# A change to a kernel

A Trainium2 kernel in raw Bass. Each change is traced through the code before it is run; then its result is given, and at the end why.

## The inputs

From the reference program:

~~~python
kernel_name = 'mk_decoder_preln_d2_seqx_r8_54b733'
~~~

The reference program's inputs, by name, type and shape:

~~~text
x: float32 [64, 64, 128]
ctx_1024: float32 [64, 64, 128]
mask_1x1xSxS2_bk0: bool [1, 1, 64, 64]
L0_attn_w_dw: float32 [128, 3]
L0_attn_w_pw: float32 [128, 128]
L0_attn_w_qkv: float32 [384, 128]
L0_attn_w_o: float32 [128, 128]
L0_attn_w_gate: float32 [128, 128]
L0_attn_b_gate: float32 [128]
L0_attn_ln_g: float32 [128]
L0_attn_ln_b: float32 [128]
L0_attn_w_moe_gate: float32 [4, 128]
L0_attn_w1: float32 [4, 512, 128]
L0_attn_b1: float32 [4, 512]
L0_attn_w2: float32 [4, 128, 512]
L0_attn_b2: float32 [4, 128]
L0_xattn_g1: float32 [128]
L0_xattn_b1: float32 [128]
L0_xattn_g2: float32 [128]
L0_xattn_b2: float32 [128]
L0_xattn_Wq: float32 [128, 1024]
L0_xattn_Wkv: float32 [128, 2048]
L0_xattn_Wout: float32 [1024, 128]
L0_ffn_router_w: float32 [8, 128]
L0_ffn_rg: float32 [8, 128, 512]
L0_ffn_ru: float32 [8, 128, 512]
L0_ffn_rd: float32 [8, 512, 128]
L0_ffn_sg: float32 [128, 1024]
L0_ffn_su: float32 [128, 1024]
L0_ffn_sd: float32 [1024, 128]
L1_attn_Wq: float32 [128, 128]
L1_attn_bq: float32 [128]
L1_attn_Wk: float32 [128, 128]
L1_attn_bk: float32 [128]
L1_attn_Wv: float32 [128, 128]
L1_attn_bv: float32 [128]
L1_attn_Wo: float32 [128, 128]
L1_attn_bo: float32 [128]
L1_xattn_Wq: float32 [128, 1024]
L1_xattn_Wk: float32 [128, 1024]
L1_xattn_Wv: float32 [128, 1024]
L1_xattn_Wo: float32 [1024, 128]
L1_xattn_rel_bias: float32 [16, 32]
L1_ffn_router_w: float32 [8, 128]
L1_ffn_router_b: float32 [8]
L1_ffn_expert_w: float32 [8, 128, 128]
L1_ffn_expert_b: float32 [8, 128]
~~~

## The kernel

This version passes the check below. Parts that the changes do not touch are left out, as marked.

~~~python
from contextlib import ExitStack
import concourse.bass as bass
from concourse import mybir
import numpy as np
F32 = mybir.dt.float32
U32 = mybir.dt.uint32
U8 = mybir.dt.uint8
ALU = mybir.AluOpType
ACT = mybir.ActivationFunctionType
AX = mybir.AxisListType
P = 128
D = 128
SEQ = 64
NSEQ = 64
TOKENS = NSEQ * SEQ
TILES = TOKENS // P
# ... lines 17 to 21 left out
HP = H // 2
# ... lines 23 to 45 left out
def over(ap, axis, count):
    shape = list(ap.shape)
    return ap.unsqueeze(axis).broadcast_to(shape[:axis] + [count] + shape[axis:])
# ... lines 49 to 59 left out
        self.rstd = sem(name + "_rstd")
        self.normed = sem(name + "_normed")
def step_of(g, d):
    return g, d
def count(step, per, extra):
    g, d = step
    return per * g + (per * d + extra)
def reach(engine, sem, value):
    if not isinstance(value, int) or value > 0:
        engine.wait_ge(sem, value)
# ... lines 70 to 81 left out
def later(step, n):
    return step_of(step[0], step[1] + n)
def norm_stats(dve, m, step, src, sem, count_of_norms, before, tiles=2):
# ... lines 85 to 93 left out
def norm_root(pool, m, step, sem, count_of_norms, before, tiles=2):
    pool.wait_ge(sem.var, count(step, count_of_norms, before + 1))
    pool.tensor_tensor(m.rstd[:, 0:tiles], m.var_eps[:, 0:tiles], m.minus_half[:, 0:tiles], ALU.pow).then_inc(sem.rstd, 1)
def norm_apply(dve, m, step, src, dst, sem, count_of_norms, before, tiles=2):
    dve.wait_ge(sem.rstd, count(step, count_of_norms, before + 1))
    for t in range(tiles):
        dve.tensor_scalar(dst(t), src(t), m.mean_var[:, t, 0:1], m.rstd[:, t:t + 1],
                          ALU.subtract, ALU.mult).then_inc(sem.normed, 1)
def linear_attention(nc, m):
# ... lines 103 to 110 left out
    with ExitStack() as ctx:
        def sb(name, shape):
            return ctx.enter_context(nc.sbuf_tensor("la_" + name, shape, F32))
        def sem(name):
            return stage_semaphore(nc, m, "la_" + name)
        xn = sb("xn", [P, GT, D])
# ... lines 117 to 138 left out
        top = sb("top", [P, GT])
# ... lines 140 to 148 left out
        ln = NormSemaphores(sem, "ln")
# ... lines 150 to 172 left out
        scores_done = sem("scores_done")
# ... lines 174 to 205 left out
        with nc.Block() as block:
# ... lines 207 to 222 left out
            def _(pe):
# ... lines 224 to 253 left out
                def score(a, rd):
                    if a is None:
                        return
                    if rd == 0:
                        pe.wait_ge(kpar_ready, count(a, 2, 2))
                    else:
                        pe.wait_ge(scores_ready, count(a, ROUNDS, rd))
                    pe.wait_ge(qpairs_ready, count(a, ROUNDS, rd + 1))
                    for b in range(2):
                        for r in range(2):
                            rows = slice(HALF * r, HALF * r + HALF)
                            mm = pe.matmul(SCORES[r][:, HL * SEQ * b:HL * SEQ * (b + 1)],
                                           kpar[rows, 2 * rd + b].rearrange("p a n -> p (a n)"),
                                           qpairs[rows, rd % 2, b].rearrange("p i q -> p (i q)"), start=True, stop=True)
                    mm.then_inc(scores_done, 1)
# ... lines 269 to 363 left out
            def _(act):
# ... lines 365 to 368 left out
                def activate(e, which):
                    if e is None:
                        return
                    for n in which:
# ... lines 373 to 377 left out
                        act.activation(hid[:, n // F0 % 2, n % F0, :], HIDDEN[n % 2], ACT.Silu,
                                       bias=w["b1"][:, n:n + 1]).then_inc(hid_ready, 1)
# ... lines 380 to 447 left out
            def _(dve):
                dve.wait_ge(m.loaded_x, 16)
                def row(step):
                    return lambda t: m.X[:, bass.ds(count(step, GT, t), 1), :]
# ... lines 452 to 461 left out
                def body(a, e, nxt):
# ... lines 463 to 547 left out
                    if a is not None:
# ... lines 549 to 554 left out
                        dve.tensor_tensor(gw[:], lg, over(top[:], 2, E0), ALU.subtract).then_inc(gw_step, 1)
# ... lines 556 to 559 left out
                dve.tensor_scalar(half_gate[:], w["b_gate"][:], 0.5, None, ALU.mult).then_inc(half_ready, 1)
                run_groups(dve, body)
                dve.wait_ge(b2_added, GROUPS)
def latent_attention(nc, m):
    w = m.w
    STEPS = TILES // 2
    SB = 2 * P // SEQ
    NS = 2 * P
    KEYS = 2 * SEQ
    UNITS = 8
    UP = HP // 2
    PROJ = HP
    FOLDS = 4
    NORMS = 3
    LEAD = 2
    LAG = 2
    with ExitStack() as ctx:
        def sb(name, shape):
            return ctx.enter_context(nc.sbuf_tensor("xa_" + name, shape, F32))
# ... lines 579 to 585 left out
        xn = sb("xn", [P, 2, D])
# ... lines 587 to 590 left out
        probs = sb("probs", [P, 4, UP, KEYS])
        probsT = sb("probsT", [P, 2, UP * P])
        top = sb("top", [P, 4, UP])
# ... lines 594 to 597 left out
        ln = NormSemaphores(sem, "ln")
# ... lines 599 to 609 left out
        scores_done = sem("scores_done")
# ... lines 611 to 616 left out
        probs_turned = sem("probs_turned")
# ... lines 618 to 627 left out
        def exists(step):
            return not isinstance(step[0], int) or step[0] + step[1] >= 0
# ... lines 630 to 634 left out
        with nc.Block() as block:
            @block.tensor
            def _(pe):
# ... lines 638 to 646 left out
                def turn_inputs(step):
                    pe.wait_ge(ln.normed, count(step, 2 * NORMS, 2 * NORMS))
# ... lines 649 to 667 left out
                def score(step, k, u):
                    seq, half = unit(u)
                    pe.wait_ge(q_ready, count(step, PROJ, UP * half + UP))
                    for n in range(UP):
                        head = 2 * (UP * half + n)
                        mm = pe.matmul(bank(u % 2)[:, KEYS * n:KEYS * n + KEYS],
                                       qT[:, k, seq, head:head + 2, :].rearrange("p a q -> p (a q)"),
                                       kvT[:, k, seq, :], start=True, stop=True)
                    mm.then_inc(scores_done, 1)
                def turn(step, u):
# ... lines 678 to 681 left out
                    mm.then_inc(probs_turned, 1)
# ... lines 683 to 696 left out
                def turn_share(share):
                    pe.wait_ge(lns.normed, count(share, 2, 2))
# ... lines 699 to 701 left out
                def body(step, k, ahead):
                    share = later(step, -LAG)
                    for s in range(UNITS if ahead >= 0 else 4):
                        here, before = ahead >= 0, not is_first(step)
# ... lines 706 to 738 left out
            def _(act):
                act.wait_ge(m.loaded_latent, m.loaded_latent_all)
                def inputs(step, k):
                    act.wait_ge(kv_turned, count(step, 1, 1))
                    for n in range(2):
                        act.activation(kvT[:, k, :, SEQ * n:SEQ * n + SEQ],
                                       seqs_of(bank(IN_BANK)[:, NS * n:NS * n + NS]), ACT.Identity,
                                       bias=w["x_affine"][:, 2 * n + 1:2 * n + 2], scale=w["x_affine"][:, 2 * n:2 * n + 1])\
# ... lines 747 to 759 left out
                def body(step, k, ahead):
                    share = later(step, -LAG)
                    for s in range(UNITS if ahead >= 0 else 4):
                        here, before = ahead >= 0, not is_first(step)
                        if s == 2 and exists(share):
                            share_rows(share)
                        if here and s >= 2 or before and s < 2:
                            u = s - 2
                            act.wait_ge(probs_turned, count(step, UNITS, u + 1))
# ... lines 769 to 799 left out
            def _(pool):
# ... lines 801 to 807 left out
                def body(step, k, ahead):
                    for s in range(UNITS if ahead >= 0 else 1):
                        if s >= 1 or not is_first(step):
                            u = s - 1
                            pool.wait_ge(inverse_ready, count(step, UNITS, u + 1))
                            pool.tensor_tensor(probs[:, u % 4], probs[:, u % 4], over(total[:, u % 4], 2, KEYS),
                                               ALU.mult).then_inc(probs_ready, 1)
# ... lines 815 to 827 left out
                pool.wait_ge(share_kept, 2 * STEPS)
            @block.vector
            def _(dve):
                dve.wait_ge(m.loaded_ctx, 16)
                def normed_share(share, part):
# ... lines 833 to 838 left out
                    else:
# ... lines 840 to 843 left out
                        dve.tensor_copy(m.share_var[:, at], m.mean_var[:, 0:2, 1]).then_inc(noted, 1)
                        dve.tensor_copy(m.share_rstd[:, at], m.rstd[:, 0:2]).then_inc(noted, 1)
                def normed(step, part):
                    def row(x):
                        return lambda t: x[:, bass.ds(count(step, 2, t), 1), :]
                    if part == 1:
                        reach(dve, kv_turned, count(step, 1, 0))
                        norm_apply(dve, m, step, row(m.C), lambda t: cn[:, t, :], ln, NORMS, 0)
                    if part == 2:
                        norm_apply(dve, m, step, row(m.X), lambda t: xn[:, t, :], ln, NORMS, 1)
                    if part == 4:
                        norm_apply(dve, m, step, lambda t: xn[:, t, :], lambda t: lat[:, t, :], ln, NORMS, 2)
                    if part == 0:
                        norm_stats(dve, m, step, row(m.C), ln, NORMS, 0)
                    if part == 1:
                        norm_stats(dve, m, step, row(m.X), ln, NORMS, 1)
                    if part == 3:
                        dve.wait_ge(ln.normed, count(step, 2 * NORMS, 4))
                        norm_stats(dve, m, step, lambda t: xn[:, t, :], ln, NORMS, 2)
                def body(step, k, ahead):
                    for s in range(UNITS if ahead >= 0 else 5):
                        here, before = ahead >= 0, not is_first(step)
                        if here and s >= 1 or before and s < 1:
                            u = s - 1
                            dve.wait_ge(exp_ready, count(step, UNITS, u + 1))
                            dve.tensor_reduce(total[:, u % 4], probs[:, u % 4], AX.X, ALU.add).then_inc(sum_ready, 1)
                            dve.wait_ge(sum_ready, count(step, UNITS, u + 1))
                            dve.reciprocal(total[:, u % 4], total[:, u % 4]).then_inc(inverse_ready, 1)
                        if here:
                            scores = bank(s % 2).rearrange("p (h k) -> p h k", k=KEYS)
                            dve.wait_ge(scores_done, count(step, UNITS, s + 1))
# ... lines 875 to 896 left out
                dve.wait_ge(x_added, STEPS)
                dve.wait_ge(noted, 2 * (STEPS - 1))
# ... lines 899 to 910 left out
def route_and_share(nc, m):
    w = m.w
    T = TILES
    UNITS = FS * GROUPS
# ... lines 915 to 917 left out
    with ExitStack() as ctx:
        def sb(name, shape, dtype=F32):
            return ctx.enter_context(nc.sbuf_tensor("rt_" + name, shape, dtype))
# ... lines 921 to 927 left out
        top = sb("top", [P, T])
# ... lines 929 to 946 left out
        ln = NormSemaphores(sem, "ln")
# ... lines 948 to 964 left out
        with nc.Block() as block:
            @block.sync
            def _(sp):
                sp.dma_start(m.biased_weights[:], m.dram["biased"]).then_inc(m.loaded_biased, 16)
# ... lines 969 to 974 left out
            def _(pe):
                pe.wait_ge(m.loaded_shared, 32)
                def turn_last():
                    pe.wait_ge(ln.normed, LAST)
# ... lines 979 to 1052 left out
            def _(dve):
# ... lines 1054 to 1058 left out
                def note_last():
                    dve.tensor_copy(m.share_var[:, T - LAST:], m.mean_var[:, 0:LAST, 1]).then_inc(noted, 1)
                    dve.tensor_copy(m.share_rstd[:, T - LAST:], m.rstd[:, 0:LAST]).then_inc(noted, 1)
                def scale_logits(part):
                    if part == 0:
                        dve.wait_ge(noted, 2)
                        dve.tensor_tensor(mean_square[:], m.share_var[:], m.share_rstd[:], ALU.mult).then_inc(routed, 1)
                        done(1)
                        dve.tensor_tensor(mean_square[:], mean_square[:], m.share_rstd[:], ALU.mult).then_inc(routed, 1)
# ... lines 1068 to 1070 left out
                    if part == 2:
                        dve.wait_ge(logits_done, 1)
                        dve.wait_ge(rms_ready, 1)
                        dve.tensor_tensor(prob[:], bank(ROUTE_BANK)[:, 0:E1 * T].rearrange("p (t e) -> p e t", e=E1),
                                          over(inverse_rms[:], 1, E1), ALU.mult).then_inc(routed, 1)
                def softmax(part):
                    if part == 0:
# ... lines 1078 to 1080 left out
                        dve.tensor_tensor(prob[:], prob[:], over(top[:], 1, E1), ALU.subtract).then_inc(routed, 1)
# ... lines 1082 to 1086 left out
                    if part == 2:
                        done(8)
                        dve.tensor_tensor(prob[:], prob[:], over(top[:], 1, E1), ALU.mult).then_inc(routed, 1)
                def pick(part, j, values, made):
# ... lines 1091 to 1093 left out
                    if part == 1:
                        done(made + 1)
                        dve.tensor_tensor(equal[:], values[:], over(ranked[:, j, :], 1, E1), ALU.is_equal).then_inc(routed, 1)
                        done(made + 2)
                        dve.tensor_tensor(equal[:], equal[:], over(w["left_ids"][:], 2, T), ALU.mult).then_inc(routed, 1)
                    if part == 2:
# ... lines 1100 to 1102 left out
                        dve.tensor_tensor(chosen[:, j], equal[:], over(first[:], 1, E1), ALU.is_equal).then_inc(routed, 1)
                def without_first():
                    done(14)
                    dve.scalar_tensor_tensor(out=rest[:], in0=chosen[:, 0], scalar=-2.0, in1=prob[:],
                                             op0=ALU.mult, op1=ALU.add).then_inc(routed, 1)
                def weigh(part):
# ... lines 1109 to 1112 left out
                    if part == 1:
# ... lines 1114 to 1116 left out
                        dve.tensor_tensor(m.pair_weights[:], ranked[:], over(pair_sum[:], 1, 2), ALU.mult).then_inc(routed, 1)
                def place(part):
                    if part == 0:
# ... lines 1120 to 1123 left out
                        dve.tensor_tensor(summed[:], summed[:], counts, ALU.subtract).then_inc(routed, 1)
                    if part == 1:
# ... lines 1126 to 1128 left out
                        dve.tensor_scalar(beyond[:], summed[:], float(CAP), float(4 * SLOTS), ALU.is_ge, ALU.mult).then_inc(routed, 1)
                    if part == 2:
                        dve.tensor_tensor(slot[:], summed[:], over(w["expert_base"][:], 2, T), ALU.add).then_inc(routed, 1)
                        done(29)
                        dve.tensor_tensor(slot[:], slot[:], beyond[:], ALU.add).then_inc(routed, 1)
                    if part == 3:
                        done(30)
                        dve.tensor_tensor(pair_slot[:], chosen[:], over(slot[:], 1, 2), ALU.mult).then_inc(routed, 1)
# ... lines 1137 to 1199 left out
def run_experts(nc, m):
    HALF = CAP // 2
    UNITS = 2 * FR
    w = m.w
    with ExitStack() as ctx:
        def sb(name, shape):
            return ctx.enter_context(nc.sbuf_tensor("ex_" + name, shape, F32))
# ... lines 1207 to 1228 left out
        with nc.Block() as block:
# ... lines 1230 to 1299 left out
            def _(dve):
                def body(e, k, ahead):
                    if ahead < 0:
                        return
                    for n in range(UNITS):
                        f, half = n // 2, n % 2
                        dve.wait_ge(silu_ready, count(e, UNITS, n + 1))
                        dve.tensor_tensor(mid[:, f, HALF * half:HALF * half + HALF], bank(UP_BANK + 2 * (n % 3))[:, 0:HALF],
                                          silu[:, n % 3, :], ALU.mult).then_inc(mid_ready, 1)
# ... lines 1309 to 1311 left out
def causal_attention(nc, m):
    w = m.w
    STEPS = TILES // 2
    NS = 2 * P
    SB = NS // SEQ
    UNITS = 2
# ... lines 1318 to 1325 left out
    with ExitStack() as ctx:
        def sb(name, shape):
            return ctx.enter_context(nc.sbuf_tensor("ca_" + name, shape, F32))
# ... lines 1329 to 1335 left out
        xn = sb("xn", [P, 2, D])
# ... lines 1337 to 1342 left out
        probs = sb("probs", [P, 2, 2 * HP, SEQ])
        probsT = sb("probsT", [P, 2, 2, J, P])
        top = sb("top", [P, 2, 2 * HP])
# ... lines 1346 to 1349 left out
        ln = NormSemaphores(sem, "ln")
# ... lines 1351 to 1370 left out
        scores_done = sem("scores_done")
# ... lines 1372 to 1374 left out
        probs_turned = sem("probs_turned")
# ... lines 1376 to 1383 left out
        with nc.Block() as block:
            @block.sync
            def _(sp):
# ... lines 1387 to 1389 left out
                for par in range(2):
                    sp.dma_start(m.skewed[par].rearrange("h (r e) -> h r e", e=OFFSETS),
                                 over(by_offset[:, OFFSETS * par:OFFSETS * par + OFFSETS], 1, SEQ)).then_inc(offsets_stored, 16)
# ... lines 1393 to 1399 left out
            def _(pe):
                pe.wait_ge(m.loaded_causal, 16)
                def turn_rows(step, k):
                    pe.wait_ge(ln.normed, count(step, 2, 2))
# ... lines 1404 to 1427 left out
                def score(step, k, u):
                    for c in range(4):
                        for g in range(QUARTERS):
                            rows = slice(QUARTER * g, QUARTER * g + QUARTER)
                            pe.matmul(bank(g)[QUARTER * c:QUARTER * c + QUARTER, 0:NS], w["ident"][rows, rows],
                                      over(w["causal_bias"][rows, c % 2, :], 1, 2 * QP), start=True, stop=False)
                    for b in range(2):
                        for g in range(QUARTERS):
                            rows = slice(QUARTER * g, QUARTER * g + QUARTER)
                            mm = pe.matmul(bank(g)[:, P * b:P * b + P], qpar[rows, k, 2 * u + b].rearrange("p a q -> p (a q)"),
                                           kpairs[rows, k, 2 * u + b].rearrange("p i n -> p (i n)"), start=False, stop=(b == 1))
                    mm.then_inc(scores_done, 1)
                def turn(step, u, b):
# ... lines 1441 to 1447 left out
                    mm.then_inc(probs_turned, 1)
# ... lines 1449 to 1475 left out
                def body(step, k, ahead):
                    here, before = ahead >= 0, has(step, 1)
# ... lines 1478 to 1519 left out
            def _(act):
# ... lines 1521 to 1525 left out
                def copies_q(step, k):
                    act.wait_ge(qk_done, count(step, 1, 1))
                    for par in range(2):
                        act.activation(qpar[:, k, :, par, :], seqs_of(bank(QK_BANK)[:, 0:NS]), ACT.Identity,
                                       bias=qbias[:, par:par + 1], scale=w["parity"][:, par:par + 1]).then_inc(q_ready, 1)
                def copies_k(step, k):
                    for i in range(QP):
                        act.activation(kpairs[:, k, :, i, :], seqs_of(bank(QK_BANK)[:, NS:]), ACT.Identity,
                                       bias=kbias[:, i:i + 1], scale=w["pair_quarter"][:, i:i + 1]).then_inc(kpairs_ready, 1)
# ... lines 1535 to 1542 left out
                def copy_turned(step, u):
                    reach(act, attn_done, count(step, UNITS, u - 1))
                    for b in range(2):
                        act.wait_ge(probs_turned, count(step, 2 * UNITS, 2 * u + b + 1))
                        act.activation(probsT[:, u, b].rearrange("p j n -> p (j n)"), bank(TURN_BANK), ACT.Copy)\
                            .then_inc(probsT_ready, 1)
                def exp(step, u):
                    act.wait_ge(less_top, count(step, UNITS, u + 1))
                    act.activation(probs[:, u], probs[:, u], ACT.Exp, scale=float(DH0) ** -0.5).then_inc(exp_ready, 1)
                def body(step, k, ahead):
                    here, before = ahead >= 0, has(step, 1)
# ... lines 1554 to 1574 left out
                act.activation(tiles_of(out_bias[0:1, :]), over(bank(1)[0:1, 0:D], 1, 2), ACT.Copy).then_inc(out_bias_ready, 1)
# ... lines 1576 to 1580 left out
            def _(pool):
# ... lines 1582 to 1589 left out
                def combine(step, k):
                    pool.wait_ge(weight_ready, count(step, 1, 1))
                    pool.wait_ge(gathered[k], count(step, 8 * PAIRS, 8 * PAIRS * (2 - k)))
                    pool.tensor_tensor(got[:, k], got[:, k], over(weight[:, k], 2, D), ALU.mult).then_inc(combined, 1)
# ... lines 1594 to 1616 left out
            def _(dve):
                def row(step):
                    return lambda t: m.X[:, bass.ds(count(step, 2, t), 1), :]
# ... lines 1620 to 1629 left out
                def normed(step):
                    reach(dve, hT_turned, count(step, 1, 0))
                    norm_apply(dve, m, step, row(step), lambda t: xn[:, t, :], ln, 1, 0)
                def softmax(step, u):
                    def by_quarter(ap):
                        return ap.rearrange("p (g n) k -> p g n k", g=QUARTERS)
                    scores = m.ps[:, 0:QUARTERS, 0:NS].rearrange("p g (n k) -> p g n k", k=SEQ)
                    dve.wait_ge(scores_done, count(step, UNITS, u + 1))
                    dve.tensor_reduce(top[:, u].rearrange("p (g n) -> p g n", g=QUARTERS), scores, AX.X, ALU.max).then_inc(top_ready, 1)
                    reach(dve, probs_turned, count(step, 2 * UNITS, 2 * u - 2))
                    dve.wait_ge(top_ready, count(step, UNITS, u + 1))
                    dve.tensor_tensor(by_quarter(probs[:, u]), scores, by_quarter(over(top[:, u], 2, SEQ)), ALU.subtract)\
                        .then_inc(less_top, 1)
                def normalise(step, k):
# ... lines 1644 to 1646 left out
                    dve.tensor_tensor(attnT[:], bank(ATTN_BANK)[:, 0:NS], rden[:], ALU.mult).then_inc(attn_ready, 1)
# ... lines 1648 to 1652 left out
                def body(step, k, ahead):
                    here, before = ahead >= 0, has(step, 1)
                    if ahead >= 4:
                        picks(later(step, 4), k)
                    if here:
# ... lines 1658 to 1662 left out
                    if here:
                        softmax(step, 1)
                    if ahead >= 2:
                        normed(later(step, 2))
                    if before:
                        normalise(later(step, -1), 1 - k)
                    if not here:
# ... lines 1670 to 1675 left out
                dve.tensor_scalar(qbias[:], w["parity"][:], w["c_bias"][:, 0:1], None, ALU.mult).then_inc(spread_bias_ready, 1)
                dve.tensor_scalar(kbias[:], w["pair_quarter"][:], w["c_bias"][:, 1:2], None, ALU.mult).then_inc(spread_bias_ready, 1)
                for first in range(2):
# ... lines 1679 to 1681 left out
                    normed(step_of(0, first))
                run_steps(dve, STEPS, body, DEPTH, LEAD)
                dve.wait_ge(x_added, STEPS)
def biased_attention(nc, m):
    w = m.w
    STEPS = TILES // 2
    NS = 2 * P
    UNITS = 4
    UH = HP // 2
# ... lines 1691 to 1693 left out
    NORMS = 4
    LEAD = 3
    LAG = 2
    with ExitStack() as ctx:
        def sb(name, shape, dtype=F32):
            return ctx.enter_context(nc.sbuf_tensor("ba_" + name, shape, dtype))
# ... lines 1700 to 1704 left out
        scaled_mask = sb("scaled_mask", [P, SEQ])
        bias = sb("bias", [P, HP, SEQ])
        xn = sb("xn", [P, NORMS, D])
# ... lines 1708 to 1713 left out
        probs = sb("probs", [P, 4, UH, 2, SEQ])
        probsT = sb("probsT", [P, 2, UH, P])
        top = sb("top", [P, 4, 2 * UH])
        total = sb("total", [P, 4, 2 * UH])
# ... lines 1718 to 1720 left out
        ln = NormSemaphores(sem, "ln")
# ... lines 1722 to 1730 left out
        scores_done = sem("scores_done")
        masked = sem("masked")
        biased = sem("biased")
# ... lines 1734 to 1739 left out
        probs_turned = sem("probs_turned")
# ... lines 1741 to 1761 left out
        def exists(step):
            return not isinstance(step[0], int) or step[0] + step[1] >= 0
        def by_head(u):
            return probs[:, u % 4].rearrange("p h b k -> p (h b) k")
        with nc.Block() as block:
# ... lines 1767 to 1771 left out
            def _(pe):
                pe.wait_ge(m.loaded_biased, 32)
                pe.wait_ge(m.loaded_top, 16)
                def turn_inputs(step):
                    pe.wait_ge(ln.normed, count(step, NORMS, NORMS))
                    pe.wait_ge(rows_ready, count(step, 1, 1))
                    copied(pe, step, -2)
                    for n, src in enumerate((xn, rows)):
# ... lines 1780 to 1799 left out
                def score(k, u):
                    t, half = unit(u)
                    at = slice(SEQ * t, SEQ * t + SEQ)
                    for n in range(UH):
                        for b in range(2):
                            part = slice(SEQ * b, SEQ * b + SEQ)
                            for par in range(2):
                                head = 2 * (UH * half + n) + par
                                mm = pe.matmul(bank(b)[SEQ * par:SEQ * par + SEQ, SEQ * n:SEQ * n + SEQ],
                                               qT[part, k, head, at], kT[part, k, head, at], start=True, stop=True)
                    mm.then_inc(scores_done, 1)
                def turn(step, u):
                    reach(pe, probs_ready, count(step, UNITS, u + 1))
                    reach(pe, probsT_ready, count(step, UNITS, u))
                    for n in range(UH):
                        mm = pe.transpose(bank(TURN_BANK)[:, P * n:P * n + P],
                                          probs[:, u % 4, n].rearrange("p b k -> p (b k)"), w["ident"][:])
                    mm.then_inc(probs_turned, 1)
                def attend(k, u):
                    t, half = unit(u)
                    for n in range(UH):
                        for par in range(2):
                            head = 2 * (UH * half + n) + par
# ... lines 1823 to 1830 left out
                    reach(pe, attn_ready, count(step, UNITS, u))
                def project(step, t):
                    pe.wait_ge(attn_ready, count(step, UNITS, 2 * t + 2))
                    if t == 0:
                        reach(pe, x_added, count(step, 1, 0))
                    for hp in range(HP):
                        mm = pe.matmul(bank(OUT_BANK)[:, P * t:P * t + P], attnT[:, t, hp, :], w["bo1"][:, hp, :],
# ... lines 1838 to 1844 stand in the diff
                    mm.then_inc(top_turned, 1)
                def top_logits(top):
                    pe.wait_ge(topT_ready, count(top, 1, 1))
                    for t in range(2):
                        mm = pe.matmul(bank(OUT_BANK)[:, NS + E1 * t:NS + E1 * t + E1],
                                       topT[:, t, :], w["router1"][:], start=True, stop=True)
                    mm.then_inc(top_logits_done, 1)
                def body(step, k, ahead):
                    here, before = ahead >= 0, not is_first(step)
                    top = later(step, -LAG)
                    for s in range(UNITS):
                        if ahead >= 1:
                            projection(later(step, 1), PER_SLOT * s)
# ... lines 1858 to 1863 stand in the diff
                            if s == 3 and exists(top):
                                pe.wait_ge(topT_ready, count(top, 1, 1))
                            project(later(step, -1), s // 2)
                        if s == 3 and exists(top):
# ... lines 1868 to 1878 stand in the diff
                            attendable(step, s - 3)
                        if ahead >= 1:
                            projection(later(step, 1), PER_SLOT * s + 2)
                        if s == UNITS - 1 and ahead >= 2:
                            turn_inputs(later(step, 2))
                        if attends:
                            attend(k if s >= 3 else 1 - k, s - 3)
# ... lines 1886 to 1889 left out
                for n in range(STEPS + 1):
                    body(step_of(0, n), n % 2, min(2, STEPS - 1 - n))
                turn_top(step_of(0, STEPS - 1))
                top_logits(step_of(0, STEPS - 1))
            @block.scalar
            def _(act):
# ... lines 1896 to 1906 left out
                def body(step, k, ahead):
                    here, before = ahead >= 0, not is_first(step)
                    top = later(step, -LAG)
                    for s in range(UNITS):
                        if ahead >= 1:
                            copy(later(step, 1), 1 - k, PER_SLOT * s)
                        if s == 2 and exists(top):
                            top_rows(top)
                        if here and s >= 2 or before and s < 2:
                            u = s - 2
                            act.wait_ge(probs_turned, count(step, UNITS, u + 1))
# ... lines 1918 to 1925 left out
                        if here and s >= 3 or before and s < 3:
# ... lines 1927 to 1931 left out
                            act.activation(attnT[:, t, UH * half:UH * half + UH, :].rearrange("p h (b q) -> p b h q", q=SEQ),
                                           m.ps[:, ATTN_BANK:ATTN_BANK + 2, 0:UH * SEQ].rearrange("p b (h q) -> p b h q", q=SEQ),
                                           ACT.Copy).then_inc(attn_ready, 1)
                        if here:
                            act.wait_ge(less_top, count(step, UNITS, s + 1))
                            act.activation(probs[:, s % 4], probs[:, s % 4], ACT.Exp).then_inc(exp_ready, 1)
# ... lines 1938 to 1941 left out
                run_steps(act, STEPS, body, lead=LEAD)
                top_rows(step_of(0, STEPS - 1))
            @block.gpsimd
            def _(pool):
                pool.wait_ge(m.loaded_ctx, 16)
                def inputs(step):
                    norm_root(pool, m, step, ln, 1, 0, NORMS)
                    reach(pool, in_turned, count(step, 1, 0))
                    pool.tensor_copy(rows[:], m.C[:, bass.ds(count(step, 2, 0), 2), :]).then_inc(rows_ready, 1)
                def keep_top(top):
                    pool.wait_ge(topT_ready, count(top, 1, 1))
# ... lines 1953 to 1973 stand in the diff
                            norm_root(pool, m, later(step, 2), ln, 1, 0, NORMS)
                inputs(step_of(0, 0))
                inputs(step_of(0, 1))
                pool.wait_ge(bias_ready, 1)
                run_steps(pool, STEPS, body, lead=LEAD)
                norm_root(pool, m, step_of(0, STEPS + LAG + 1), ln, 1, 0, NORMS)
                keep_top(step_of(0, STEPS - 2))
                keep_top(step_of(0, STEPS - 1))
            @block.vector
            def _(dve):
                dve.wait_ge(m.loaded_top, 16)
                def row(step):
                    def tile(t):
                        src = later(step, -2 - LAG) if t >= 2 else step
                        if isinstance(step[0], int):
                            src = step_of(0, min(max(src[0] + src[1], 0), STEPS - 1))
                        return m.X[:, bass.ds(count(src, 2, t % 2), 1), :]
                    return tile
                def stats(step):
                    top = later(step, -2 - LAG)
# ... lines 1994 to 2006 stand in the diff
                                      bank(OUT_BANK)[:, NS:NS + 2 * E1].rearrange("p (t e) -> p t e", e=E1),
                                      over(w["router_b"][:], 1, 2), ALU.add).then_inc(top_logits_ready, 1)
                def copy(step, k, n):
                    if n % 2:
                        dve.wait_ge(proj_done, count(step, PROJ, n + 1))
                        dve.tensor_copy(projected(k, n), proj_bank(n)).then_inc(proj_odd, 1)
                def body(step, k, ahead):
                    here, before = ahead >= 0, not is_first(step)
# ... lines 2015 to 2020 stand in the diff
                            dve.tensor_reduce(total[:, u % 4], by_head(u), AX.X, ALU.add).then_inc(sum_ready, 1)
                            dve.wait_ge(sum_ready, count(step, UNITS, u + 1))
# ... lines 2023 to 2040 stand in the diff
                            dve.wait_ge(top_ready, count(step, UNITS, s + 1))
                            dve.tensor_tensor(by_head(s), by_head(s), over(top[:, s % 4], 2, SEQ), ALU.subtract)\
                                .then_inc(less_top, 1)
                        if s == 3 and exists(later(step, -LAG)):
                            top_scores(later(step, -LAG))
                        if s == 3 and before:
                            dve.wait_ge(out_done, count(step, 2, 0))
                            out = m.X[:, bass.ds(count(step, 2, -2), 2), :]
# ... lines 2049 to 2055 stand in the diff
                dve.tensor_scalar(hidden[:], mask[:], 1.0, -LOWEST, ALU.subtract, ALU.mult).then_inc(bias_step, 1)
                dve.tensor_scalar(scaled_mask[:], mask[:], DHX ** -0.5, None, ALU.mult).then_inc(bias_step, 1)
                dve.tensor_tensor(bias[:], m.bias_values[:].rearrange("p (h k) -> p h k", h=HP), over(mask[:], 1, HP), ALU.mult)\
                    .then_inc(bias_step, 1)
                dve.wait_ge(bias_step, 4)
                dve.tensor_tensor(bias[:], bias[:], over(hidden[:], 1, HP), ALU.add).then_inc(bias_ready, 1)
# ... lines 2062 to 2071 stand in the diff
    w = m.w
    BUFFERS = 3
    ADDS = 3
    with ExitStack() as ctx:
        def sb(name, shape, dtype=F32):
            return ctx.enter_context(nc.sbuf_tensor("te_" + name, shape, dtype))
        def sem(name):
            return stage_semaphore(nc, m, "te_" + name)
        prob = sb("prob", [P, TILES, E1])
        top = sb("top", [P, TILES])
# ... lines 2082 to 2105 left out
        def experts(t):
            first_bank = 2 * (t % BUFFERS)
            return m.ps[:, first_bank:first_bank + 2, :].rearrange("p a n -> p (a n)").rearrange("p (e d) -> p e d", e=E1)
        with nc.Block() as block:
# ... lines 2110 to 2118 left out
            def _(pe):
# ... lines 2120 to 2138 left out
                def bias(g):
# ... lines 2140 to 2142 left out
                for g in range(GROUPS):
# ... lines 2144 to 2150 left out
                    bias(g)
# ... lines 2152 to 2194 left out
            def _(dve):
                def route():
# ... lines 2197 to 2199 left out
                    dve.tensor_tensor(prob[:], lg[:], over(top[:], 2, E1), ALU.subtract).then_inc(routed, 1)
# ... lines 2201 to 2204 left out
                    dve.tensor_tensor(chosen[:], prob[:], over(top[:], 2, E1), ALU.is_equal).then_inc(routed, 1)
# ... lines 2206 to 2208 left out
                    dve.tensor_tensor(prob[:], chosen[:], over(w["left_ids"][:], 1, TILES), ALU.mult).then_inc(routed, 1)
                    dve.wait_ge(routed, 7)
                    dve.tensor_reduce(first[:], prob[:], AX.X, ALU.max).then_inc(routed, 1)
                    dve.tensor_tensor(top[:], top[:], total[:], ALU.mult).then_inc(routed, 1)
                    dve.wait_ge(routed, 8)
                    dve.tensor_tensor(chosen[:], prob[:], over(first[:], 2, E1), ALU.is_equal).then_inc(reduced, 1)
                    dve.wait_ge(routed, 9)
                    dve.wait_ge(reduced, 1)
                    dve.tensor_tensor(chosen[:], chosen[:], over(top[:], 2, E1), ALU.mult).then_inc(routed, 1)
                    dve.wait_ge(routed, ROUTED)
                def add_experts(n):
                    t = 2 * n
                    dve.wait_ge(experts_done, t + 1)
                    dve.tensor_tensor(products[:, n % 2], experts(t), over(chosen[:, t, :], 2, D), ALU.mult).then_inc(multiplied, 1)
# ... lines 2223 to 2226 left out
                    row = m.X[:, t, :]
                    dve.tensor_tensor(row, row, summed[:, n % 2, :], ALU.add).then_inc(added, 1)
# ... lines 2229 to 2237 left out
PACKS = {
# ... lines 2239 to 2248 left out
    "biased": [("bq", (INNER,)), ("bk", (INNER,)), ("bv1", (INNER,)), ("bo1", (HP, D))],
# ... lines 2250 to 2252 left out
def decoder(nc, dram, out):
    with ExitStack() as ctx:
# ... lines 2255 to 2257 left out
        def sb(name, shape, dtype=F32):
            return ctx.enter_context(nc.sbuf_tensor(name, shape, dtype))
        def sem(name):
            return ctx.enter_context(nc.semaphore(name))
        m.X = sb("X", [P, TILES, D])
        m.C = sb("C", [P, TILES, D])
        m.ps = ctx.enter_context(nc.psum_tensor("ps", [P, 8, 512], F32))
        m.bank = lambda n: m.ps[:, n, :]
        m.bn = sb("bn", [P, GT, 6])
        m.mean_var = sb("mean_var", [P, GT, 2])
        m.var_eps = sb("var_eps", [P, GT])
        m.rstd = sb("rstd", [P, GT])
# ... lines 2270 to 2368 left out
def bucket_rows():
# ... lines 2370 to 2377 left out
    row = np.arange(P)[:, None, None]
# ... lines 2379 to 2450 left out
~~~

## The check

Each version is built for the chip and then run in the instruction-level simulator with its race detector on. The run must end, and the outputs must be finite and agree with the reference within bounds. A version can fail by a data race, a semaphore race, a deadlock, NaN or inf, wrong values, a read of memory that it has not written, or a refusal by the build. The simulator fills memory that was never written with NaN and refuses most reads of bytes that still belong to an earlier tile.

## Change 1, to the kernel above

~~~diff
--- before.py
+++ after.py
@@ -1838,7 +1838,8 @@
                                        start=(hp == 0), stop=(hp == HP - 1))
                     mm.then_inc(out_done, 1)
                 def turn_top(top):
-                    pe.wait_ge(ln.normed, count(top, NORMS, NORMS * (LAG + 3)))
+                    without_inputs = max(top[0] + top[1] + LAG + 2 - STEPS, 0)
+                    pe.wait_ge(ln.normed, count(top, NORMS, NORMS * (LAG + 3) - 2) - 2 * without_inputs)
                     reach(pe, top_logits_ready, count(top, 1, 0))
                     for t in range(2):
                         mm = pe.transpose(bank(OUT_BANK)[:, NS + P * t:NS + P * t + P], xn[:, 2 + t, :], w["ident"][:])
@@ -1858,6 +1859,9 @@
                         if s == 0 and ahead == 0:
                             copied(pe, step, PROJ - 2)
                             copied(pe, step, PROJ - 1)
+                        if ahead == 0:
+                            reach(pe, masked, count(step, UNITS, s))
+                            score(k, s)
                         if s == 2 and exists(top):
                             turn_top(top)
                         if before and s % 2:
@@ -1868,11 +1872,9 @@
                             top_logits(top)
                         if here and s >= 2 or before and s < 2:
                             turn(step, s - 2)
-                        if here:
+                        if ahead >= 1:
                             reach(pe, masked, count(step, UNITS, s))
-                        if ahead >= 1:
                             projection(later(step, 1), PER_SLOT * s + 1)
-                        if here:
                             score(k, s)
                         attends = here and s >= 3 or before and s < 3
                         if attends:
@@ -1953,21 +1955,25 @@
                     reach(pool, keep_begun, count(top, 1, 0))
                     pool.tensor_tensor(m.pool_spare[:, 0, :], m.minus_half[:], m.minus_half[:], ALU.add).then_inc(keep_begun, 1)
                     pool.tensor_copy(m.turned_rows[:, bass.ds(count(top, 2, 0), 2), :], topT[:]).then_inc(topT_kept, 1)
+                def add_bias(step, u):
+                    part = bias[:, UH * (u % 2):UH * (u % 2) + UH, :]
+                    pool.wait_ge(masked, count(step, UNITS, u + 1))
+                    pool.tensor_tensor(probs[:, u % 4], probs[:, u % 4], over(part, 2, 2), ALU.add).then_inc(biased, 1)
                 def body(step, k, ahead):
                     if ahead < 0:
                         keep_top(later(step, -LAG - 1))
                     for s in range(UNITS if ahead >= 0 else 1):
                         if s == 0 and ahead >= 0 and exists(later(step, -LAG - 1)):
                             keep_top(later(step, -LAG - 1))
+                        if ahead == 0:
+                            add_bias(step, s)
                         if s >= 1 or not is_first(step):
                             u = s - 1
                             pool.wait_ge(inverse_ready, count(step, UNITS, u + 1))
                             pool.tensor_tensor(by_head(u), by_head(u), over(total[:, u % 4], 2, SEQ), ALU.mult)\
                                 .then_inc(probs_ready, 1)
-                        if ahead >= 0:
-                            part = bias[:, UH * (s % 2):UH * (s % 2) + UH, :]
-                            pool.wait_ge(masked, count(step, UNITS, s + 1))
-                            pool.tensor_tensor(probs[:, s % 4], probs[:, s % 4], over(part, 2, 2), ALU.add).then_inc(biased, 1)
+                        if ahead >= 1:
+                            add_bias(step, s)
                         if ahead >= 2 and s == 0:
                             inputs(later(step, 2))
                         elif s == 0:
@@ -1994,13 +2000,24 @@
                     if exists(top):
                         dve.wait_ge(x_added, count(top, 1, 1))
                     norm_stats(dve, m, step, row(step), ln, 1, 0, NORMS)
-                def normed(step):
+                def normed(step, tiles):
                     top = later(step, -2 - LAG)
-                    if not isinstance(step[0], int) or step[0] + step[1] <= STEPS:
+                    dve.wait_ge(ln.rstd, count(step, 1, 1))
+                    if 0 in tiles:
+                        if isinstance(step[0], int) and step[0] + step[1] >= STEPS:
+                            return
                         reach(dve, in_turned, count(step, 1, 0))
-                    if exists(top):
+                    if 2 in tiles and exists(top):
                         reach(dve, top_turned, count(top, 1, 0))
-                    norm_apply(dve, m, step, row(step), lambda t: xn[:, t, :], ln, 1, 0, NORMS)
+                    for t in tiles:
+                        dve.tensor_scalar(xn[:, t, :], row(step)(t), m.mean_var[:, t, 0:1], m.rstd[:, t:t + 1],
+                                          ALU.subtract, ALU.mult).then_inc(ln.normed, 1)
+                def mask_scores(step, u):
+                    dve.wait_ge(scores_done, count(step, UNITS, u + 1))
+                    reach(dve, probs_turned, count(step, UNITS, u - 3))
+                    dve.tensor_tensor(probs[:, u % 4].rearrange("p n b k -> p b n k"),
+                                      m.ps[:, 0:2, 0:UH * SEQ].rearrange("p b (n k) -> p b n k", k=SEQ),
+                                      over(over(scaled_mask[:], 1, UH), 1, 2), ALU.mult).then_inc(masked, 1)
                 def top_scores(top):
                     dve.wait_ge(top_logits_done, count(top, 1, 1))
                     dve.tensor_tensor(m.top_logits[:, bass.ds(count(top, 2, 0), 2), :],
@@ -2015,6 +2032,8 @@
                     for s in range(UNITS):
                         if ahead >= 1:
                             copy(later(step, 1), 1 - k, PER_SLOT * s)
+                        if ahead == 0:
+                            mask_scores(step, s)
                         if here and s >= 1 or before and s < 1:
                             u = s - 1
                             dve.wait_ge(exp_ready, count(step, UNITS, u + 1))
@@ -2023,18 +2042,15 @@
                             dve.reciprocal(total[:, u % 4], total[:, u % 4]).then_inc(inverse_ready, 1)
                         if ahead >= 1:
                             copy(later(step, 1), 1 - k, PER_SLOT * s + 1)
-                        if here:
-                            dve.wait_ge(scores_done, count(step, UNITS, s + 1))
-                            reach(dve, probs_turned, count(step, UNITS, s - 3))
-                            dve.tensor_tensor(probs[:, s % 4].rearrange("p n b k -> p b n k"),
-                                              m.ps[:, 0:2, 0:UH * SEQ].rearrange("p b (n k) -> p b n k", k=SEQ),
-                                              over(over(scaled_mask[:], 1, UH), 1, 2), ALU.mult).then_inc(masked, 1)
+                        if s == 1:
+                            normed(later(step, 2), (2, 3))
                         if ahead >= 1:
+                            mask_scores(step, s)
                             copy(later(step, 1), 1 - k, PER_SLOT * s + 2)
                         if s == 0:
                             stats(later(step, 2))
                         if s == 1:
-                            normed(later(step, 2))
+                            normed(later(step, 2), (0, 1))
                         if here:
                             dve.wait_ge(biased, count(step, UNITS, s + 1))
                             dve.tensor_reduce(top[:, s % 4], by_head(s), AX.X, ALU.max).then_inc(top_ready, 1)
@@ -2049,7 +2065,7 @@
                             dve.tensor_tensor(out, bank(OUT_BANK)[:, 0:NS].rearrange("p (t n) -> p t n", n=P), out, ALU.add)\
                                 .then_inc(x_added, 1)
                 stats(step_of(0, 0))
-                normed(step_of(0, 0))
+                normed(step_of(0, 0), range(NORMS))
                 dve.wait_ge(loaded_mask, 32)
                 dve.tensor_copy(mask[:], mask_bits[:]).then_inc(bias_step, 1)
                 dve.wait_ge(bias_step, 1)
@@ -2062,10 +2078,10 @@
                 for n in range(PROJ):
                     copy(step_of(0, 0), 0, n)
                 stats(step_of(0, 1))
-                normed(step_of(0, 1))
+                normed(step_of(0, 1), range(NORMS))
                 run_steps(dve, STEPS, body, lead=LEAD)
                 stats(step_of(0, STEPS + LAG + 1))
-                normed(step_of(0, STEPS + LAG + 1))
+                normed(step_of(0, STEPS + LAG + 1), (2, 3))
                 top_scores(step_of(0, STEPS - 1))
                 dve.wait_ge(top_logits_ready, STEPS)
 def top_expert(nc, m):
~~~

### Trace

1. Hunks in order.
 - PE `turn_top`: a new threshold on `ln.normed`.
 - PE body, `ahead == 0`: `masked` wait and `score(k, s)` (banks 0 and 1) move to the front of the slot.
 - PE body, later lines: the old score position is kept for `ahead >= 1` only.
 - Pool: `add_bias` factored out. For `ahead == 0` it runs before the `probs_ready` multiply (`masked`, `biased`, `probs`).
 - DVE `normed(step, tiles)`: four normalisations can be split into (2, 3) and (0, 1). The (0, 1) part returns early for steps at or past STEPS. `mask_scores` is factored out.
 - DVE body: for `ahead == 0` the mask comes first. At s == 1 with `ahead >= 1`, tiles (2, 3) come before the mask and (0, 1) after it.
 - DVE prologue calls use `range(NORMS)`; the final call uses `(2, 3)`.

2. Counts on `ln.normed`. TILES = 4096/128 = 32, so STEPS = S = 16. The prologue runs normed(0) and normed(1) with four tiles: 4, then 8. Body n normalises j = n + 2. At j = 2, (2, 3) brings 10 and (0, 1) brings 12. In general the counts are 4j+2 and then 4j+4, while j < 16. j = 16 adds only 2, giving 66; j = 17 gives 68, j = 18 gives 70, and the explicit j = 19 gives 72.

3. Does `turn_top` wait for exactly the tiles (2, 3) of its rows? `row` takes tiles 2 and 3 from `later(step, -2 - LAG)`, so the rows of `top` belong to j = top + 4. The threshold is 4·top + 18 − 2·max(top + 4 − 16, 0), which is 4j + 2 − 2·max(j − 16, 0).
 - top = 0: j = 4, value 18, count after its (2, 3) = 18.
 - top = 6: 42, equal to 4·10+2.
 - top = 12: j = 16, 66.
 - top = 13: 70 − 2 = 68. top = 14: 74 − 4 = 70. top = 15: 78 − 6 = 72.
 All match the totals of step 2. `max` needs integers; PE uses `for n in range(STEPS + 1): body(step_of(0, n), ...)`, so they are. The prologue's opposite tile order does not matter, since j = 0 and 1 carry no top.

4. Does another waiter lose increments? `turn_inputs` waits `count(step, NORMS, NORMS)` = 4j+4, and in the body is called only for `ahead >= 2`, hence j ≤ 15, where all four are made. The printed body of `norm_stats` is left out. Latent attention issues an explicit `dve.wait_ge(ln.normed, count(step, 2 * NORMS, 4))` before its own `norm_stats`, which suggests no such wait inside it. `norm_root` waits `sem.var` only.

5. Can the early return misfire or be skipped when `step[0]` is a loop value? For j = 16, a symbolic `row` would index `m.X` at tile 32, beyond TILES; only the integer branch clamps with `min(..., STEPS - 1)`. So bodies with j ≥ 16 must already be integer steps, and the return happens there. It does not fire for the prologue's j = 0 and 1. The final call names (2, 3), so it does not return.

6. Overwrites of `xn`. Tiles (0, 1) wait `in_turned` ≥ j, meaning inputs 0..j−1 have been transposed. Tiles (2, 3) wait `top_turned` ≥ j−4, meaning tops up to j−5 have been transposed. Each pair keeps the guard for its own reader. Tiles 0 and 1 are skipped for j ≥ 16, where no `turn_inputs` reads them.

7. `m.rstd` and `m.mean_var`. Both parts wait `ln.rstd` ≥ j+1. Could Pool replace `rstd` between the two parts? The next `norm_root` waits `var` of j+1, whose increment comes from `stats` in the next body's s == 0, behind both parts on DVE. The Trainium skill gives the VectorE queue as strict FIFO, and a dependent DVE operation starts behind the earlier one's drain. The new read of `rstd` is therefore before the overwrite. `mean_var` is rewritten by that same later `stats`.

8. Does moving (2, 3) ahead of the mask at s == 1 make a cycle? Pool produces `rstd` in s == 0, after `add_bias(step, 0)` (needs mask 0) and the multiply of unit −1 (needs `inverse_ready` from DVE slot 0). Its `in_turned` wait comes after `rstd`. Nothing in that chain needs mask 1. The `top_turned` target, n−2, is met by PE in body n−1. No cycle.

9. Last step, n = 15, PE. Slot 0: `copied(PROJ-2)` and `copied(PROJ-1)` precede the score, so the projection copies are awaited before `qT` and `kT` are read; their bodies are left out, but their place before `score` is kept. `masked` ≥ 60 means step 14's masks have left banks 0 and 1. Slot 1 waits 61, which is mask 0. Each overwrite of the score banks still waits its reader; `scores_done` keeps one increment per unit.

10. Last step, DVE, Pool and `probs`. Mask s writes `probs[:, s % 4]` and waits `probs_turned` ≥ 60 + s − 3.
 - s = 0: 57, unit 0 of step 14, turned in its slot 2.
 - s = 1: unit 1, turned in slot 3.
 - s = 2: unit 2, turned by PE slot 0 of this step, ahead of score 2.
 - s = 3: unit 3, turned in PE slot 1, which needs Pool's slot 0 multiply.
 Slot 0 multiply needs DVE's slot 0 reciprocal, which stands after mask 0 only. So mask 3 is reachable.
 In Pool slot s, `add_bias` waits mask s, which no longer stands behind the softmax of s−1. It touches slot s%4, while the multiply touches (s−1)%4. DVE then waits `biased` ≥ 60+s+1 and gets it after `add_bias`.

11. Cycle test at slot 2 of n = 15. PE scores 2 after mask 1, then `turn_top(13)` waits 68; DVE makes that at slot 1 for j = 17, before mask 1. PE turn of unit 0 waits Pool's slot 1 multiply, which waits DVE's slot 1 reciprocal, which waits ACT's exp at slot 0. PE slot 3 waits `topT_ready`, made by ACT `top_rows` at its slot 2 after `top_turned`. ACT's slot 1 exp needs `less_top` of DVE slot 1, which needs `biased` 1, which follows score 1. All edges point backward.

12. Steps with `ahead >= 1`: PE keeps masked wait, projection, score; Pool keeps multiply then bias; DVE keeps copy, mask, copy. With `ahead < 0`, no score, mask or bias is made on any of the three. Increments on `masked`, `biased` and `scores_done` stay at 64 each.

13. Operands: `add_bias` and `mask_scores` repeat the old access patterns on the same engines; Pool still touches SBUF only. The `tensor_scalar` matches `norm_apply`. No buffer is added.

14. Weighing. The riskiest new access is PE's read of `xn[:, 2:4]` under the lowered threshold, closed by the count table of steps 2 and 3, tail included. The residue is the unprinted `norm_stats` and `run_steps`. No fault follows from the printed lines, so a pass is forecast.

Verdict before the run: it passes the check (chance of passing: 87 in 100).

### Result

The version passed the check. It also gave the right result on a Trainium2 chip.

## Why change 1 passed

A near version failed with a data race:

~~~text
RaceCondition: Single-core race (core 0)
WRITE(X) without proper synchronization with prior op READ(X) which is DVE instruction #2838, but this WRITE is only synchronized with DVE instructions through #2837.
Prior Instruction I-16210 : DVE TensorScalarPtr wait:S[ba_ln_rstd]>=19 out=[dt.float32@ba_xn_set:[[512, 128], [1, 128]]] in=[dt.float32@X_set+3840:[[4096, 128], [1, 128]], dt.float32@mean_var_set:[[8, 128], [1, 1]], dt.float32@rstd_set:[[4, 128], [1, 1]]] op0=AluOpType.subtract reverse0=False op1=AluOpType.mult reverse1=False apply_transpose=False is_tensor_scalar_addr=False is_scalar_tensor_tensor=False is_tensor_tensor_scan=False negate_second_output=False  update:S[ba_ln_normed]++1
[cut]
~~~

From that version to this one:

~~~diff
--- before.py
+++ after.py
@@ -1839,5 +1839,6 @@
                     mm.then_inc(out_done, 1)
                 def turn_top(top):
-                    pe.wait_ge(ln.normed, count(top, NORMS, NORMS * (LAG + 3) - 2))
+                    without_inputs = max(top[0] + top[1] + LAG + 2 - STEPS, 0)
+                    pe.wait_ge(ln.normed, count(top, NORMS, NORMS * (LAG + 3) - 2) - 2 * without_inputs)
                     reach(pe, top_logits_ready, count(top, 1, 0))
                     for t in range(2):
@@ -2003,5 +2004,7 @@
                     top = later(step, -2 - LAG)
                     dve.wait_ge(ln.rstd, count(step, 1, 1))
-                    if 0 in tiles and (not isinstance(step[0], int) or step[0] + step[1] <= STEPS):
+                    if 0 in tiles:
+                        if isinstance(step[0], int) and step[0] + step[1] >= STEPS:
+                            return
                         reach(dve, in_turned, count(step, 1, 0))
                     if 2 in tiles and exists(top):
~~~

A write of `m.X` must be ordered, through some semaphore wait or an explicit drain, behind every earlier read of the tiles it overwrites; in the last body, which makes no masks, that order hangs on PE's wait on `ln.normed`. In the near version only the `in_turned` wait was skipped for late steps, so the (0, 1) part still ran there. The message's read waits `ba_ln_rstd` ≥ 19, so j = 18; offset 3840 is tile 30, and its output is `xn` tile 0. That matches the clamp `min(max(src[0] + src[1], 0), STEPS - 1)`: a normalisation nobody consumes.

The writer is cut. Likely it is the `x_added` write of tiles 30 and 31 in the same body: it waits `out_done`, which PE raises after `turn_top(14)`. That wait was 4·14 + 18 = 74, reached after tiles 2 and 3 of j = 18 (72 + 2). Synchronisation would end at #2837, one before tile 0's read, as the message says.

The original waited 56 + 20 = 76, covering all four tiles. Here the `return` removes these reads for j ≥ 16, and `without_inputs` lowers 74 to 70, the count now made. The new threshold without the return was not run.

For j < 16 `turn_inputs` waits 4j + 4, covering tiles 0 and 1 before the projections that lead to the write. The rule comes from the message and code; this version also ran correctly on a chip.

The trace in hindsight. The forecast was right. Steps 3 and 5 decided it: the recounted thresholds 66, 68, 70, 72 and the integer return. Step 6 treated the skip only as harmless to `xn`; no step traced the overwrite of `m.X`, which the near run shows was the live risk.

Step 7, "starts behind the earlier one's drain": the Trainium skill says an instruction that is not held starts earlier, and that the drain is no data-visibility fence.

Step 11, "before mask 1": at `ahead == 0`, `mask_scores(step, s)` opens the slot, so mask 1 precedes `normed`; still no cycle, since score 1 is issued before `turn_top(13)`.

Step 4 rested on unprinted `norm_stats`, step 5 on unprinted `run_steps`, step 9 on `copied`. The pass settles the doubts about cycles and counts for the simulator run.

To carry over. When a block of reads is split and a consumer's wait is lowered to cover only one part, check which later overwrites of the source relied on the old full count, especially in clamped tail steps whose results nobody uses.
